# A change to a kernel

A Trainium2 kernel in Tile for eight cores. Each change is traced through the code before it is run; then its result is given, and at the end why.

## The inputs

From the reference program:

~~~python
kernel_name = 'mk_conv_preact_d2_conv_nchw384_ef7619'
~~~

The reference program's inputs, by name, type and shape, before any split over the cores:

~~~text
x: bfloat16 [8, 384, 32, 32]
L0_conv_ln_w: bfloat16 [384]
L0_conv_ln_b: bfloat16 [384]
L0_conv_in_proj_w: bfloat16 [1536, 384]
L0_conv_conv_w: bfloat16 [768, 3]
L0_conv_conv_b: bfloat16 [768]
L0_conv_x_proj_w: bfloat16 [56, 768]
L0_conv_dt_proj_w: bfloat16 [768, 24]
L0_conv_dt_proj_b: bfloat16 [768]
L0_conv_A_log: bfloat16 [768, 16]
L0_conv_D: bfloat16 [768]
L0_conv_out_proj_w: bfloat16 [384, 768]
L0_conv_mlp_w1: bfloat16 [1536, 384]
L0_conv_mlp_b1: bfloat16 [1536]
L0_conv_mlp_w2: bfloat16 [384, 1536]
L0_conv_mlp_b2: bfloat16 [384]
L1_conv_gate_w: bfloat16 [384, 4]
L1_conv_gate_b: bfloat16 [4]
L1_conv_w1: bfloat16 [4, 384, 384]
L1_conv_b1: bfloat16 [4, 384]
L1_conv_w2: bfloat16 [4, 384, 384]
L1_conv_b2: bfloat16 [4, 384]
~~~

## The kernel

This version passes the check below. Parts that the changes do not touch are left out, as marked.

~~~python
# ... lines 1 to 4 stand in the diff
F32 = mybir.dt.float32
BF = mybir.dt.bfloat16
AF = mybir.ActivationFunctionType
ALU = mybir.AluOpType
AX = mybir.AxisListType
ET = mybir.EngineType
P = 128
CT = 3
DB = 6
NS = 16
HT = 12
L = 1024
TC = 512
NB = TC // P
def input_shard_spec():
    return {"x": (("core_a", "core_b", "hbm"), None, None, None)}
def kernel(tc, ins, outs):
    nc = tc.nc
    out = outs[0]
    with ExitStack() as es:
        es.enter_context(nc.allow_low_precision(reason="bf16 operands"))
        es.enter_context(nc.allow_non_contiguous_dma(reason="small parameter loads"))
        K = Kern(tc, ins, out, es)
        with tc.manual_schedule(engines={ET.PE, ET.Activation, ET.DVE, ET.Pool, ET.SP}):
            K.run()
class Kern:
    def __init__(self, tc, ins, out, es):
        self.tc, self.nc, self.ins, self.out, self.es = tc, tc.nc, ins, out, es
        self.cp = es.enter_context(tc.tile_pool(name="cp", bufs=1))
        self.ps = es.enter_context(tc.tile_pool(name="ps", bufs=1, space=bass.MemoryType.PSUM))
        self.dram = es.enter_context(tc.tile_pool(name="dr", bufs=1, space=bass.MemoryType.DRAM))
    def c(self, shape, dt, name, tag=None, bufs=1):
        return self.cp.tile(shape, dt, name=name, tag=tag or name, bufs=bufs)
    def g(self, dt=F32, tag="g", shape=None):
        n = 512 if dt == F32 else 1024
        bufs = {"g": 3, "b": 3, "y": 2}[tag]
        t = self.ps.tile([P, n], dt, name="ps" + tag, tag=tag, bufs=bufs)
        return t
    def act(self, out, in_, func, bias=0.0, scale=1.0):
        return self.nc.scalar.activation(out, in_, func, bias=bias, scale=scale)
    def transpose_units(self, nat, nblk_in, ncols, dst, pin=P):
        nc = self.nc
        units = []
        for k in range(ncols // P):
            for j0 in range(0, nblk_in, 8):
                jn = min(8, nblk_in - j0)
                def unit(k=k, j0=j0, jn=jn):
                    ps = self.g(BF)
                    for j in range(jn):
                        nc.tensor.transpose(
                            ps[:, j * P:(j + 1) * P], nat[:, j0 + j, k * P:(k + 1) * P], self.ident[:]
                        )
                    self.act(dst[:, k, j0 * P:(j0 + jn) * P], ps[:, 0:jn * P], AF.Copy)
                units.append(unit)
        return units
# ... lines 60 to 86 stand in the diff
        for name, n in (
            ("L0_conv_ln_w", 3), ("L0_conv_ln_b", 3), ("L0_conv_conv_b", 6), ("L0_conv_dt_proj_b", 6),
            ("L0_conv_D", 6), ("L0_conv_mlp_b1", 12), ("L0_conv_mlp_b2", 3), ("L1_conv_b1", 12),
        ):
            src = ins[name]
            if len(src.shape) == 2:
# ... lines 93 to 120 stand in the diff
        self.ones = self.c([P, P], BF, "ones")
        nc.gpsimd.memset(self.ones[:], 1.0)
        self.ident = self.c([P, P], BF, "ident")
        nc.gpsimd.affine_select(
            self.ident[:], self.ones[:], pattern=[[1, P]], compare_op=ALU.is_equal, fill=0.0,
            base=0, channel_multiplier=-1,
# ... lines 127 to 133 stand in the diff
        def col(name):
# ... lines 135 to 146 stand in the diff
        nc.vector.tensor_copy(self.w_x[:, :, 0:24], pxv[:, :, 0:24])
# ... lines 148 to 160 stand in the diff
        nc.gpsimd.affine_select(
            self.dconv[:].rearrange("p j k q -> p (j k) q"),
            cwf[:].rearrange("p j k -> p (j k)").unsqueeze(2).to_broadcast([P, DB * 3, P]),
            pattern=[[0, DB * 3], [1, P]], compare_op=ALU.is_equal, fill=0.0, base=0, channel_multiplier=-1,
        )
        self.dskip = self.c([P, DB, P], BF, "dskip")
        rD = self.vec_at["L0_conv_D"]
        nc.gpsimd.affine_select(
# ... lines 169 to 177 stand in the diff
        for k in range(CT):
            nc.vector.bn_aggr(mv[:, k, :], stats[:, k, :, :])
# ... lines 180 to 195 stand in the diff
        nc.vector.tensor_scalar(var[:], var[:], 0.0, 1e-5, op0=ALU.max, op1=ALU.add)
        sc = self.c([P, CT], F32, nm + "sc")
        self.act(sc[:], var[:], AF.Ln)
        self.act(sc[:], sc[:], AF.Exp, scale=-0.5)
        sh = self.c([P, CT], F32, nm + "sh")
        nc.vector.scalar_tensor_tensor(
# ... lines 202 to 245 stand in the diff
                ps[:], lhsT=w[:, k, col0:col0 + P], rhs=self.xn[:, k, ch * TC:(ch + 1) * TC],
# ... lines 247 to 254 stand in the diff
                pss = []
                for j in range(j0, j0 + 3):
                    ps = self.g()
                    self.mm3(ps, self.w_in, (DB + j) * P, ch)
                    pss.append(ps)
                for j, ps in zip(range(j0, j0 + 3), pss):
                    zs = self.c([P, TC], BF, "zs", tag="zs", bufs=8)
                    self.act(zs[:], ps[:], AF.Silu)
# ... lines 263 to 272 stand in the diff
            def unit(j0=j0):
                for j in range(j0, j0 + 3):
                    ps = self.g()
                    self.mm3(ps, self.w_in, j * P, ch)
                    xm = self.c([P, TC + 2], BF, "xm", tag="xm", bufs=3)
                    nc.gpsimd.tensor_copy(xm[:, 0:2], self.xtail[:, j, :])
                    self.act(xm[:, 2:TC + 2], ps[:], AF.Copy)
                    nc.gpsimd.tensor_copy(self.xtail[:, j, :], xm[:, TC:TC + 2])
                    xms[j] = xm
            units.append(unit)
            def unit(j0=j0):
                pss = []
                for j in range(j0, j0 + 3):
                    ps = self.g()
                    for k in range(3):
                        nc.tensor.matmul(
                            ps[:], lhsT=self.dconv[:, j, k, :], rhs=xms[j][:, k:k + TC], start=(k == 0), stop=(k == 2)
                        )
                    pss.append(ps)
                for j, ps in zip(range(j0, j0 + 3), pss):
                    xc = self.c([P, TC], BF, "xc", tag="xc", bufs=9)
# ... lines 294 to 322 stand in the diff
                for j in range(j0, j0 + 3):
                    ps = self.g()
                    nc.tensor.matmul(
                        ps[:], lhsT=self.w_dt[:, j * P:(j + 1) * P], rhs=self.dbc[0:24, :], start=True, stop=True
                    )
                    pss.append(ps)
                us = []
                for j, ps in zip(range(j0, j0 + 3), pss):
# ... lines 331 to 338 stand in the diff
            def unit(j0=j0):
                for j, u in zip(range(j0, j0 + 3), self.us):
                    pt = self.g(BF)
                    for tb in range(NB):
                        nc.tensor.transpose(pt[:, tb * P:(tb + 1) * P], u[:, tb * P:(tb + 1) * P], self.ident[:])
                    uT = self.c([P, NB, P], BF, "uT", tag="uT", bufs=8)
# ... lines 345 to 352 stand in the diff
        n4 = slice(q * 4, q * 4 + 4)
        dg = self.c([P, NB, 4, P], BF, "dg", tag="dg", bufs=5)
        for tb in range(NB):
            nc.gpsimd.affine_select(
                dg[:, tb, :, :], self.bt[:, tb, n4].unsqueeze(2).to_broadcast([P, 4, P]),
                pattern=[[0, 4], [1, P]], compare_op=ALU.is_equal, fill=0.0, base=0, channel_multiplier=-1,
# ... lines 359 to 365 stand in the diff
        units = []
        self.w_out = self.c([P, DB, 384], BF, "w_out")
        units += self.transpose_units(self.nat_out, CT, 768, self.w_out)
        def stage(name, src, J, cols, tag, box):
            def load():
                nat = self.c([P, J, cols], BF, "nat", tag="nat", bufs=2)
                nc.sync.dma_start(out=nat[:], in_=src)
                box.append(nat)
            return load
        def later(name, src, J, cols, tag):
            box = []
            us = [stage(name, src, J, cols, tag, box)]
            def mk(i):
                def unit():
                    if len(box) == 1:
                        w = self.c([P, cols // P, J * P], BF, name, tag=tag)
                        setattr(self, name, w)
                        box.append(self.transpose_units(box[0], J, cols, w))
                    box[1][i]()
                return unit
            n = (cols // P) * ((J + 7) // 8)
            return us + [mk(i) for i in range(n)]
        units += later("w_m1", ins["L0_conv_mlp_w1"].rearrange("(j p) c -> p j c", p=P), HT, 384, "w_m1")
        units += later("w_m2", ins["L0_conv_mlp_w2"].rearrange("(j p) c -> p j c", p=P), CT, HT * P, "w_m2")
        self.moe_units = later(
# ... lines 391 to 405 stand in the diff
            self.act(t[:], self.dt[ch, db][:], AF.Exp, scale=self.A[:, db, n:n + 1])
# ... lines 407 to 424 stand in the diff
            for tb in range(NB):
                nc.tensor.matmul(
                    pb[:, tb * P:(tb + 1) * P], lhsT=self.uT[ch, db][:, tb, :], rhs=self.diag[ch, q][:, tb, i, :],
                    start=True, stop=True,
                )
            if n % 2 == 0:
                h2 = self.c([P, 2, TC], BF, "h2", tag="h2", bufs=4)
            init = 0.0 if ch == 0 else self.state[:, db, n:n + 1]
            nc.vector.tensor_tensor_scan(
# ... lines 434 to 460 stand in the diff
        if n == 1:
            yp = self.g(tag="y")
            yps[ch, db] = yp
            nc.tensor.matmul(yp[:], lhsT=self.dskip[:, db, :], rhs=self.xc[ch, db][:], start=True, stop=False)
        yp = yps[ch, db]
        for i in range(2):
            nc.tensor.matmul(yp[:], lhsT=self.ident[:], rhs=hc[:, i, :], start=False, stop=(n == NS - 1 and i == 1))
        if n == NS - 1:
            yg = self.c([P, TC], BF, "yg", tag="yg", bufs=6)
            nc.vector.tensor_tensor(yg[:], yp[:], self.zs[ch, db][:], op=ALU.mult)
            self.yg[ch, db] = yg
    def mlp_units(self, ch, tags=("g",)):
        nc = self.nc
        s = slice(ch * TC, (ch + 1) * TC)
        units = []
# ... lines 476 to 493 stand in the diff
                    box[h0 // 6] = self.c([P, 6, TC], BF, "hid", tag="nat", bufs=2)
                pss = []
                for h in range(h0, h0 + 3):
                    ps = self.g()
                    for k in range(CT):
                        nc.tensor.matmul(
                            ps[:], lhsT=self.w_m1[:, k, h * P:(h + 1) * P], rhs=box["t1"][:, k, :],
                            start=(k == 0), stop=(k == CT - 1),
                        )
                    pss.append(ps)
                for h, ps in zip(range(h0, h0 + 3), pss):
                    self.act(box[h // 6][:, h % 6, :], ps[:], AF.Gelu, bias=self.v["L0_conv_mlp_b1"](h))
            units.append(unit)
        for k in range(CT):
            def unit(k=k):
                ps = self.g()
                for h in range(HT):
                    nc.tensor.matmul(
                        ps[:], lhsT=self.w_m2[:, h, k * P:(k + 1) * P], rhs=box[h // 6][:, h % 6, :],
                        start=(h == 0), stop=(h == HT - 1),
                    )
                nc.vector.scalar_tensor_tensor(
                    self.xt[:, k, s], ps[:], self.v["L0_conv_mlp_b2"](k), self.xt[:, k, s], op0=ALU.add, op1=ALU.add
                )
                nc.vector.bn_stats(self.st2[:, k, ch, :], self.xt[:, k, s])
            units.append(unit)
        return units
    def tail(self):
        nc, tc = self.nc, self.tc
        for u in self.mlp_units(1):
            u()
        nc.scalar.preload_act_table_set("natural_log_exp_and_others")
        sc, sh = self.gn_affine(self.st2, "g2")
        xn = self.xn
        for k in range(CT):
            nc.vector.tensor_scalar(
                xn[:, k, :], self.xt[:, k, :], sc[:, k:k + 1], sh[:, k:k + 1], op0=ALU.mult, op1=ALU.add
            )
        NT = L // P
        pg = self.g()
        for tb in range(NT):
            for k in range(CT):
                nc.tensor.matmul(
                    pg[:, tb * 4:tb * 4 + 4], lhsT=xn[:, k, tb * P:(tb + 1) * P], rhs=self.gw[:, k, :],
                    start=(k == 0), stop=False,
                )
            nc.tensor.matmul(pg[:, tb * 4:tb * 4 + 4], lhsT=self.ones[0:1, :], rhs=self.gb[:], start=False, stop=True)
        t3 = lambda nm: self.c([P, NT, 4], F32, nm)
        t2 = lambda nm: self.c([P, NT], F32, nm)
        bc = lambda a: a[:].unsqueeze(2).to_broadcast([P, NT, 4])
        sco, m = t3("sco"), t2("gmx")
        pgv = pg[:, 0:NT * 4].rearrange("p (t e) -> p t e", e=4)
        nc.vector.reduce_max(m[:], pgv, axis=AX.X)
        nc.vector.tensor_tensor(sco[:], pgv, bc(m), op=ALU.subtract)
        self.act(sco[:], sco[:], AF.Exp)
# ... lines 549 to 551 left out
        nc.vector.tensor_tensor(sco[:], sco[:], bc(sm), op=ALU.mult)
# ... lines 553 to 558 left out
        for i in range(2):
            nc.vector.reduce_max(v[i][:], sco[:], axis=AX.X)
            nc.vector.tensor_tensor(key[:], sco[:], bc(v[i]), op=ALU.is_equal)
            nc.vector.tensor_tensor(key[:], key[:], rank[:], op=ALU.mult)
            nc.vector.reduce_max(km[:], key[:], axis=AX.X)
            nc.vector.tensor_tensor(oh[:, :, i, :], key[:], bc(km), op=ALU.is_equal)
            if i == 0:
                nc.vector.scalar_tensor_tensor(
                    sco[:], oh[:, :, 0, :], -4.0, sco[:], op0=ALU.mult, op1=ALU.add
                )
        w1 = t2("w1")
        nc.vector.tensor_tensor(w1[:], v[1][:], v[0][:], op=ALU.subtract)
        self.act(w1[:], w1[:], AF.Exp)
        nc.vector.tensor_scalar(w1[:], w1[:], 1.0, None, op0=ALU.add)
# ... lines 573 to 582 left out
        with tc.collective(replica_groups=[list(range(8))], shared_outs=[allf[:]], sems=1) as cc:
# ... lines 584 to 592 left out
        pd = self.c([P, 4], F32, "pd")
        nc.vector.tensor_tensor(pd[:], pf[:, 0:4], p1[:], op=ALU.subtract)
        cT = self.c([P, NT, 4], BF, "cT")
        tmp = t3("ctmp")
        nc.vector.tensor_tensor(tmp[:], bc(w1), pd[:].unsqueeze(1).to_broadcast([P, NT, 4]), op=ALU.mult)
        nc.vector.tensor_tensor(cT[:], tmp[:], p1[:].unsqueeze(1).to_broadcast([P, NT, 4]), op=ALU.add)
        ce = self.c([4, L], BF, "ce", tag="dA", bufs=7)
        w1bc = self.c([P, L], BF, "w1bc", tag="dA", bufs=7)
        for h in range(2):
            pc = self.g()
            pw = self.g()
            for i in range(4):
                tb = h * 4 + i
                nc.tensor.matmul(pc[0:4, i * P:(i + 1) * P], lhsT=cT[:, tb, :], rhs=self.ident[:], start=True, stop=True)
                nc.tensor.matmul(
                    pw[:, i * P:(i + 1) * P], lhsT=w1b[:, tb:tb + 1].to_broadcast([P, P]), rhs=self.ident[:],
# ... lines 609 to 613 left out
        for e in range(4):
            t = self.c([P, L], BF, "cbc%d" % e, tag="cb", bufs=5)
            nc.vector.tensor_scalar(t[:], w1bc[:], pd[:, e:e + 1], p1[:, e:e + 1], op0=ALU.mult, op1=ALU.add)
            cbc.append(t)
        res = self.xt
        for h in range(2):
            s = slice(h * 512, (h + 1) * 512)
            hd = []
            for e in range(4):
                t = self.c([P, CT, 512], BF, "hd", tag="dg", bufs=5)
                hd.append(t)
                for d in range(CT):
                    ps = self.g()
                    for k in range(CT):
                        nc.tensor.matmul(
                            ps[:], lhsT=self.w_e1[:, k, (e * CT + d) * P:(e * CT + d + 1) * P], rhs=xn[:, k, s],
                            start=(k == 0), stop=(k == CT - 1),
                        )
                    self.act(t[:, d, :], ps[:], AF.Relu, bias=self.v["L1_conv_b1"](e * CT + d))
                    nc.vector.tensor_tensor(t[:, d, :], t[:, d, :], cbc[e][:, s], op=ALU.mult)
            for k in range(CT):
                ps = self.g(tag="b")
                nc.tensor.matmul(ps[:], lhsT=self.b2[:, k * P:(k + 1) * P], rhs=ce[:, s], start=True, stop=False)
# ... lines 637 to 643 left out
        for h in range(2):
            for k in range(CT):
                every = self.c([P, 8, 512], BF, "every", tag="nat", bufs=2)
                with tc.collective(replica_groups=[list(range(8))], shared_outs=[every[:]], sems=1) as cc:
# ... lines 648 to 657 left out
~~~

## The check

Each version is built for the chip and then run in the instruction-level simulator with its race detector on. The run must end, and the outputs must be finite and agree with the reference within bounds. A version can fail by a data race, a semaphore race, a deadlock, NaN or inf, wrong values, a read of memory that it has not written, or a refusal by the build. The simulator fills memory that was never written with NaN and refuses most reads of bytes that still belong to an earlier tile. Tile gives a tile its slot at its first write; tiles of one tag take their slots in the order in which the code first writes them, while other ready work may be reordered; a deadlock over slots is found when the kernel is built.

## Change 1, to the kernel above

~~~diff
--- before.py
+++ after.py
@@ -1,4 +1,5 @@
 from contextlib import ExitStack
+import ml_dtypes
 import numpy as np
 import concourse.bass as bass
 from concourse import mybir
@@ -60,27 +61,24 @@
     def run(self):
         self.load()
         self.params()
-        self.groupnorm_layernorm()
-        for u in self.prologue_units(0, z=False):
-            u()
-        z0 = self.z_units(0)
-        side0 = z0 + self.late_units() + self.prologue_units(1, z=True)
-        self.scan_all(side0)
+        sc, sh = self.groupnorm1()
+        self.layernorm0(sc, sh)
+        self.first_chunk(sc, sh)
+        self.scan_all()
         self.tail()
     def load(self):
         nc, ins = self.nc, self.ins
         self.xt = self.c([P, CT, L], BF, "xt")
         xv = ins["x"][0].rearrange("(k p) h w -> p k (h w)", p=P)
         for k in range(CT):
-            nc.sync.dma_start(out=self.xt[:, k, :], in_=xv[:, k, :])
+            (nc.sync, nc.scalar, nc.sync)[k].dma_start(out=self.xt[:, k, :], in_=xv[:, k, :])
+        grp = (np.arange(384)[:, None] // 12 == np.arange(384)[None, :] // 12)
+        gt = nc.inline_tensor(np.ascontiguousarray(grp.astype(ml_dtypes.bfloat16)), name="grpmat")
+        self.gmat = self.c([P, CT, 384], BF, "gmat")
+        nc.scalar.dma_start(out=self.gmat[:], in_=gt[:, :].rearrange("(k p) c -> p k c", p=P))
         self.nat_in = self.c([P, HT, 384], BF, "nat_in", tag="nat", bufs=2)
-        nc.scalar.dma_start(
-            out=self.nat_in[:], in_=ins["L0_conv_in_proj_w"].rearrange("(j p) c -> p j c", p=P)
-        )
-        grp = (np.arange(384)[:, None] // 12 == np.arange(384)[None, :] // 12) / 12.0
-        gt = nc.inline_tensor(np.ascontiguousarray(grp.astype(np.float32)), name="grpmat")
-        self.gmat = self.c([P, CT, 384], F32, "gmat")
-        nc.sync.dma_start(out=self.gmat[:], in_=gt[:, :].rearrange("(k p) c -> p k c", p=P))
+        wv = ins["L0_conv_in_proj_w"].rearrange("(j p) c -> p j c", p=P)
+        nc.sync.dma_start(out=self.nat_in[:, 0:6, :], in_=wv[:, 0:6, :])
         self.rows = self.c([64, P], BF, "rows")
         r = 0
         self.vec_at = {}
@@ -93,28 +91,29 @@
                 src = src.rearrange("e (k p) -> (e k) p", p=P)
             else:
                 src = src.rearrange("(k p) -> k p", p=P)
-            nc.sync.dma_start(out=self.rows[r:r + n, :], in_=src)
+            (nc.sync if r % 2 else nc.scalar).dma_start(out=self.rows[r:r + n, :], in_=src)
             self.vec_at[name] = r
             r += n
         self.nrows = r
         self.cw = self.c([P, DB, 3], BF, "cw")
-        nc.sync.dma_start(out=self.cw[:], in_=ins["L0_conv_conv_w"].rearrange("(j p) k -> p j k", p=P))
+        nc.gpsimd.dma_start(out=self.cw[:], in_=ins["L0_conv_conv_w"].rearrange("(j p) k -> p j k", p=P))
         self.nat_x = self.c([56, DB * P], BF, "nat_x")
-        nc.sync.dma_start(out=self.nat_x[:], in_=ins["L0_conv_x_proj_w"][:, :])
+        nc.gpsimd.dma_start(out=self.nat_x[:], in_=ins["L0_conv_x_proj_w"][:, :])
         self.nat_dt = self.c([P, DB, 24], BF, "nat_dt")
-        nc.sync.dma_start(out=self.nat_dt[:], in_=ins["L0_conv_dt_proj_w"].rearrange("(j p) r -> p j r", p=P))
+        nc.gpsimd.dma_start(out=self.nat_dt[:], in_=ins["L0_conv_dt_proj_w"].rearrange("(j p) r -> p j r", p=P))
         self.alog = self.c([P, DB, NS], BF, "alog")
-        nc.sync.dma_start(out=self.alog[:], in_=ins["L0_conv_A_log"].rearrange("(j p) n -> p j n", p=P))
+        nc.gpsimd.dma_start(out=self.alog[:], in_=ins["L0_conv_A_log"].rearrange("(j p) n -> p j n", p=P))
+        nc.sync.dma_start(out=self.nat_in[:, 6:12, :], in_=wv[:, 6:12, :])
         self.gw = self.c([P, CT, 4], BF, "gw")
+        self.gb = self.c([1, 4], BF, "gb")
+        self.b2 = self.c([4, 384], BF, "b2")
+        self.nat_out = self.c([P, CT, 768], BF, "nat_out", tag="nat", bufs=2)
+    def late_loads(self):
+        nc, ins = self.nc, self.ins
+        nc.sync.dma_start(out=self.nat_out[:], in_=ins["L0_conv_out_proj_w"].rearrange("(j p) d -> p j d", p=P))
         nc.sync.dma_start(out=self.gw[:], in_=ins["L1_conv_gate_w"].rearrange("(k p) e -> p k e", p=P))
-        self.gb = self.c([1, 4], BF, "gb")
         nc.sync.dma_start(out=self.gb[:], in_=ins["L1_conv_gate_b"].rearrange("(a e) -> a e", a=1))
-        self.b2 = self.c([4, 384], BF, "b2")
         nc.sync.dma_start(out=self.b2[:], in_=ins["L1_conv_b2"][:, :])
-        self.nat_out = self.c([P, CT, 768], BF, "nat_out", tag="nat", bufs=2)
-        nc.sync.dma_start(
-            out=self.nat_out[:], in_=ins["L0_conv_out_proj_w"].rearrange("(j p) d -> p j d", p=P)
-        )
     def params(self):
         nc = self.nc
         nc.scalar.preload_act_table_set("natural_log_exp_and_others")
@@ -127,7 +126,30 @@
         )
         self.inv_c = self.c([P, P], BF, "inv_c")
         nc.gpsimd.memset(self.inv_c[:], 1.0 / P)
-        pv = self.g(BF)
+        self.eps = self.c([P, 1], F32, "eps")
+        nc.gpsimd.memset(self.eps[:], 1e-5)
+        self.w_x = self.c([P, DB, 64], BF, "w_x")
+        nc.gpsimd.memset(self.w_x[:], 0.0)
+        self.xtail = self.c([P, DB, 2], BF, "xtail")
+        nc.gpsimd.memset(self.xtail[:], 0.0)
+        self.state = self.c([P, DB, NS], BF, "state")
+        self.st1 = self.c([P, CT, 2, 6], F32, "st1")
+        for k in range(CT):
+            for h in range(2):
+                nc.vector.bn_stats(self.st1[:, k, h, :], self.xt[:, k, h * 512:(h + 1) * 512])
+        self.w_in = self.c([P, CT, HT * P], BF, "w_in", tag="w_in")
+        for k in range(CT):
+            self.w_in_unit(k, 0)
+    def w_in_unit(self, k, half):
+        ps = self.g(BF, tag=("g", "b")[half])
+        for j in range(6):
+            self.nc.tensor.transpose(
+                ps[:, j * P:(j + 1) * P], self.nat_in[:, half * 6 + j, k * P:(k + 1) * P], self.ident[:]
+            )
+        self.act(self.w_in[:, k, half * 768:half * 768 + 768], ps[:, 0:768], AF.Copy)
+    def params2(self):
+        nc = self.nc
+        pv = self.g(BF, tag="y")
         nc.tensor.transpose(pv[:, 0:self.nrows], self.rows[0:self.nrows, :], self.ident[0:self.nrows, 0:self.nrows])
         self.vec = self.c([P, 64], F32, "vec")
         nc.vector.tensor_copy(self.vec[:, 0:self.nrows], pv[:, 0:self.nrows])
@@ -135,12 +157,7 @@
             r = self.vec_at[name]
             return lambda k: self.vec[:, r + k:r + k + 1]
         self.v = {n: col(n) for n in self.vec_at}
-        self.w_in = self.c([P, CT, HT * P], BF, "w_in", tag="w_in")
-        for u in self.transpose_units(self.nat_in, HT, 384, self.w_in):
-            u()
-        self.w_x = self.c([P, DB, 64], BF, "w_x")
-        nc.gpsimd.memset(self.w_x[:], 0.0)
-        px = self.g(BF)
+        px = self.g(BF, tag="y")
         for j in range(DB):
             nc.tensor.transpose(px[:, j * 56:(j + 1) * 56], self.nat_x[:, j * P:(j + 1) * P], self.ident[0:56, 0:56])
         pxv = px[:, 0:DB * 56].rearrange("p (j r) -> p j r", j=DB)
@@ -148,13 +165,13 @@
         nc.vector.tensor_copy(self.w_x[:, :, 48:64], pxv[:, :, 24:40])
         nc.vector.tensor_copy(self.w_x[:, :, 32:48], pxv[:, :, 40:56])
         self.w_dt = self.c([24, DB * P], BF, "w_dt")
-        pd = self.g(BF)
+        pd = self.g(BF, tag="y")
         for j in range(DB):
             nc.tensor.transpose(pd[0:24, j * P:(j + 1) * P], self.nat_dt[:, j, :], self.ident[:])
         nc.vector.tensor_copy(self.w_dt[:], pd[0:24, 0:DB * P])
         self.A = self.c([P, DB, NS], F32, "A")
         self.act(self.A[:], self.alog[:], AF.Exp)
-        nc.vector.tensor_scalar(self.A[:], self.A[:], -1.0, None, op0=ALU.mult)
+        nc.gpsimd.tensor_scalar(self.A[:], self.A[:], -1.0, None, op0=ALU.mult)
         self.dconv = self.c([P, DB, 3, P], BF, "dconv")
         cwf = self.c([P, DB, 3], F32, "cwf")
         nc.gpsimd.tensor_copy(cwf[:], self.cw[:])
@@ -169,9 +186,6 @@
             self.dskip[:], self.vec[:, rD:rD + DB].unsqueeze(2).to_broadcast([P, DB, P]),
             pattern=[[0, DB], [1, P]], compare_op=ALU.is_equal, fill=0.0, base=0, channel_multiplier=-1,
         )
-        self.xtail = self.c([P, DB, 2], BF, "xtail")
-        nc.vector.memset(self.xtail[:], 0.0)
-        self.state = self.c([P, DB, NS], BF, "state")
     def gn_affine(self, stats, nm):
         nc = self.nc
         mv = self.c([P, CT, 2], F32, nm + "mv")
@@ -180,16 +194,21 @@
         sq = self.c([P, CT, 1], F32, nm + "sq")
         nc.vector.tensor_tensor(sq[:], mv[:, :, 0:1], mv[:, :, 0:1], op=ALU.mult)
         nc.vector.tensor_tensor(mv[:, :, 1:2], mv[:, :, 1:2], sq[:], op=ALU.add)
-        pg = self.g()
+        mh = self.c([P, CT, 2, 2], BF, nm + "mh")
+        nc.vector.tensor_copy(mh[:, :, 0, :], mv[:])
+        nc.vector.tensor_tensor(mh[:, :, 1, :], mv[:], mh[:, :, 0, :], op=ALU.subtract)
+        pg = self.g(tag="y")
         for ko in range(CT):
-            ks = [k for k in range(CT) if abs(k - ko) <= 1]
-            for i, k in enumerate(ks):
+            ks = [(k, i) for k in range(CT) if abs(k - ko) <= 1 for i in range(2)]
+            for i, (k, part) in enumerate(ks):
                 nc.tensor.matmul(
-                    pg[:, ko * 2:ko * 2 + 2], lhsT=self.gmat[:, k, ko * P:(ko + 1) * P], rhs=mv[:, k, :],
+                    pg[:, ko * 2:ko * 2 + 2], lhsT=self.gmat[:, k, ko * P:(ko + 1) * P], rhs=mh[:, k, part, :],
                     start=(i == 0), stop=(i == len(ks) - 1),
                 )
         gm = self.c([P, CT, 2], F32, nm + "gm")
-        nc.vector.tensor_copy(gm[:], pg[:, 0:CT * 2].rearrange("p (k s) -> p k s", s=2))
+        nc.vector.tensor_scalar(
+            gm[:], pg[:, 0:CT * 2].rearrange("p (k s) -> p k s", s=2), 1.0 / 12.0, None, op0=ALU.mult
+        )
         nc.vector.tensor_tensor(sq[:], gm[:, :, 0:1], gm[:, :, 0:1], op=ALU.mult)
         var = self.c([P, CT], F32, nm + "var")
         nc.vector.tensor_tensor(var[:].unsqueeze(2), gm[:, :, 1:2], sq[:], op=ALU.subtract)
@@ -202,44 +221,128 @@
             sh[:].unsqueeze(2), gm[:, :, 0:1], -1.0, sc[:].unsqueeze(2), op0=ALU.mult, op1=ALU.mult
         )
         return sc, sh
-    def groupnorm_layernorm(self):
-        nc = self.nc
-        st = self.c([P, CT, 2, 6], F32, "st1")
-        for k in range(CT):
-            for h in range(2):
-                nc.vector.bn_stats(st[:, k, h, :], self.xt[:, k, h * 512:(h + 1) * 512])
-        sc, sh = self.gn_affine(st, "g1")
+    def groupnorm1(self):
+        r = self.gn_affine(self.st1, "g1")
         self.xn = self.c([P, CT, L], BF, "xn")
+        return r
+    def ln_norm(self, h, sc, sh):
+        s = slice(h * 512, (h + 1) * 512)
+        for k in range(CT):
+            self.nc.vector.tensor_scalar(
+                self.xn[:, k, s], self.xt[:, k, s], sc[:, k:k + 1], sh[:, k:k + 1], op0=ALU.mult, op1=ALU.add
+            )
+        pm = self.g(tag="y")
+        for k in range(CT):
+            self.nc.tensor.matmul(pm[:], lhsT=self.inv_c[:], rhs=self.xn[:, k, s], start=(k == 0), stop=(k == 2))
+        return pm
+    def ln_center(self, h, k, pm, sq, pool):
+        s = slice(h * 512, (h + 1) * 512)
+        d = self.c([P, 512], BF, "lnd", tag="yg", bufs=6)
+        self.nc.vector.scalar_tensor_tensor(
+            d[:], pm[:], -1.0 / 3.0, self.xn[:, k, s], op0=ALU.mult, op1=ALU.add
+        )
+        if pool:
+            self.nc.gpsimd.tensor_tensor(sq[:, k, :], d[:], d[:], op=ALU.mult)
+        else:
+            self.act(sq[:, k, :], d[:], AF.Square)
+        return d
+    def ln_rstd(self, sq):
+        pe = self.g(tag="y")
+        for k in range(CT):
+            self.nc.tensor.matmul(pe[:], lhsT=self.inv_c[:], rhs=sq[:, k, :], start=(k == 0), stop=(k == 2))
+        v = self.c([P, 512], F32, "lnv", tag="dA", bufs=7)
+        self.act(v[:], pe[:], AF.Ln, bias=self.eps[:], scale=1.0 / 3.0)
+        rs = self.c([P, 512], BF, "lnr", tag="yg", bufs=6)
+        self.act(rs[:], v[:], AF.Exp, scale=-0.5)
+        return rs
+    def ln_out(self, h, ds, rs):
+        s = slice(h * 512, (h + 1) * 512)
+        nc = self.nc
+        for k in range(CT):
+            nc.vector.tensor_tensor(ds[k][:], ds[k][:], rs[:], op=ALU.mult)
+        for k in range(CT):
+            nc.vector.tensor_scalar(
+                self.xn[:, k, s], ds[k][:], self.v["L0_conv_ln_w"](k), self.v["L0_conv_ln_b"](k),
+                op0=ALU.mult, op1=ALU.add,
+            )
+    def layernorm0(self, sc, sh):
         sq = self.c([P, CT, 512], BF, "xsq", tag="scr", bufs=1)
-        for h in range(2):
-            s = slice(h * 512, (h + 1) * 512)
-            for k in range(CT):
-                nc.vector.tensor_scalar(
-                    self.xn[:, k, s], self.xt[:, k, s], sc[:, k:k + 1], sh[:, k:k + 1], op0=ALU.mult, op1=ALU.add
+        pm = self.ln_norm(0, sc, sh)
+        ds = [self.ln_center(0, k, pm, sq, False) for k in range(CT)]
+        rs = self.ln_rstd(sq)
+        self.params2()
+        self.ln_out(0, ds, rs)
+    def first_chunk(self, sc, sh):
+        nc = self.nc
+        self.xc, self.dt, self.uT, self.diag, self.Cb, self.zs, self.cd, self.bt = ({} for _ in range(8))
+        xms, ds1 = [], []
+        sq1 = self.c([P, CT, 512], BF, "xsq", tag="scr", bufs=1)
+        for j in range(DB):
+            ps = self.g(tag=("g", "b")[j // 3])
+            self.mm3(ps, self.w_in, j * P, 0)
+            if j == 0:
+                pm1 = self.ln_norm(1, sc, sh)
+            if j % 2 == 0:
+                ds1.append(self.ln_center(1, j // 2, pm1, sq1, True))
+            xm = self.c([P, TC + 2], BF, "xm0", tag="xm", bufs=3) if j < 3 else self.c([P, TC + 2], BF, "xm0", tag="u", bufs=3)
+            nc.gpsimd.tensor_copy(xm[:, 0:2], self.xtail[:, j, :])
+            if j % 2:
+                nc.vector.tensor_copy(xm[:, 2:TC + 2], ps[:])
+            else:
+                self.act(xm[:, 2:TC + 2], ps[:], AF.Copy)
+            nc.gpsimd.tensor_copy(self.xtail[:, j, :], xm[:, TC:TC + 2])
+            xms.append(xm)
+        rs1 = self.ln_rstd(sq1)
+        for j in range(DB):
+            ps = self.g(tag=("g", "b")[j // 3])
+            for k in range(3):
+                nc.tensor.matmul(ps[:], lhsT=self.dconv[:, j, k, :], rhs=xms[j][:, k:k + TC], start=(k == 0), stop=(k == 2))
+            xc = self.c([P, TC], BF, "xc", tag="xc", bufs=9)
+            self.act(xc[:], ps[:], AF.Silu, bias=self.v["L0_conv_conv_b"](j))
+            self.xc[0, j] = xc
+        self.dbc_unit(0, evac=nc.vector.tensor_copy)
+        self.ln_out(1, ds1, rs1)
+        for j in range(DB):
+            ps = self.g(tag=("g", "b")[j // 3])
+            nc.tensor.matmul(ps[:], lhsT=self.w_dt[:, j * P:(j + 1) * P], rhs=self.dbc[0:24, :], start=True, stop=True)
+            dt = self.c([P, TC], BF, "dt", tag="dt", bufs=8)
+            self.act(dt[:], ps[:], AF.Softplus, bias=self.v["L0_conv_dt_proj_b"](j))
+            self.dt[0, j] = dt
+        for j in range(DB):
+            u = self.c([P, TC + 2], BF, "u", tag="u", bufs=3)
+            nc.vector.tensor_tensor(u[:, 0:TC], self.dt[0, j][:], self.xc[0, j][:], op=ALU.mult)
+            pt = self.g(BF, tag="y")
+            for tb in range(NB):
+                nc.tensor.transpose(pt[:, tb * P:(tb + 1) * P], u[:, tb * P:(tb + 1) * P], self.ident[:])
+            uT = self.c([P, NB, P], BF, "uT", tag="uT", bufs=8)
+            nc.vector.tensor_copy(uT[:], pt[:, 0:NB * P].rearrange("p (t d) -> p t d", t=NB))
+            self.uT[0, j] = uT
+            if j == 0:
+                for q in range(4):
+                    self.bc_group(0, q)
+    def dbc_unit(self, ch, evac):
+        nc = self.nc
+        ps = self.g(tag="y" if ch == 0 else "g")
+        for j in range(DB):
+            nc.tensor.matmul(
+                ps[0:48, :], lhsT=self.w_x[:, j, 0:48], rhs=self.xc[ch, j][:], start=(j == 0), stop=(j == DB - 1)
+            )
+        dbc = self.c([48, TC], BF, "dbc", tag="dbc", bufs=1)
+        evac(dbc[:], ps[0:48, :])
+        self.dbc = dbc
+        cd = self.dram.tile([NS, TC], BF, name="cd%d" % ch)
+        nc.sync.dma_start(out=cd[:, :], in_=dbc[32:48, :])
+        self.cd[ch] = cd
+        pb = self.g(tag="y" if ch == 0 else "g")
+        for tb in range(NB):
+            for j in range(DB):
+                nc.tensor.matmul(
+                    pb[:, tb * NS:(tb + 1) * NS], lhsT=self.xc[ch, j][:, tb * P:(tb + 1) * P],
+                    rhs=self.w_x[:, j, 48:64], start=(j == 0), stop=(j == DB - 1),
                 )
-                nc.gpsimd.tensor_tensor(sq[:, k, :], self.xn[:, k, s], self.xn[:, k, s], op=ALU.mult)
-            pm, pe = self.g(), self.g()
-            for k in range(CT):
-                nc.tensor.matmul(pm[:], lhsT=self.inv_c[:], rhs=self.xn[:, k, s], start=(k == 0), stop=(k == 2))
-            for k in range(CT):
-                nc.tensor.matmul(pe[:], lhsT=self.inv_c[:], rhs=sq[:, k, :], start=(k == 0), stop=(k == 2))
-            m = self.c([P, 512], F32, "lnm", tag="dA", bufs=7)
-            self.act(m[:], pm[:], AF.Copy, scale=1.0 / 3.0)
-            v = self.c([P, 512], F32, "lnv", tag="dA", bufs=7)
-            nc.vector.tensor_tensor(v[:], m[:], m[:], op=ALU.mult)
-            nc.vector.scalar_tensor_tensor(v[:], pe[:], 1.0 / 3.0, v[:], op0=ALU.mult, op1=ALU.subtract)
-            nc.vector.tensor_scalar(v[:], v[:], 0.0, 1e-5, op0=ALU.max, op1=ALU.add)
-            self.act(v[:], v[:], AF.Ln)
-            rs = self.c([P, 512], BF, "lnr", tag="yg", bufs=6)
-            self.act(rs[:], v[:], AF.Exp, scale=-0.5)
-            for k in range(CT):
-                d = self.c([P, 512], BF, "lnd", tag="yg", bufs=6)
-                nc.vector.tensor_tensor(d[:], self.xn[:, k, s], m[:], op=ALU.subtract)
-                nc.vector.tensor_tensor(d[:], d[:], rs[:], op=ALU.mult)
-                nc.vector.tensor_scalar(
-                    self.xn[:, k, s], d[:], self.v["L0_conv_ln_w"](k), self.v["L0_conv_ln_b"](k),
-                    op0=ALU.mult, op1=ALU.add,
-                )
+        bt = self.c([P, NB, NS], F32, "bt", tag="bt", bufs=1)
+        evac(bt[:], pb[:, 0:NB * NS].rearrange("p (t n) -> p t n", t=NB))
+        self.bt = bt
     def mm3(self, ps, w, col0, ch):
         for k in range(CT):
             self.nc.tensor.matmul(
@@ -247,8 +350,6 @@
                 start=(k == 0), stop=(k == CT - 1),
             )
     def z_units(self, ch):
-        if not hasattr(self, "zs"):
-            self.zs = {}
         units = []
         for j0 in (0, 3):
             def unit(j0=j0):
@@ -263,10 +364,8 @@
                     self.zs[ch, j] = zs
             units.append(unit)
         return units
-    def prologue_units(self, ch, z):
-        nc = self.nc
-        if not hasattr(self, "xc"):
-            self.xc, self.dt, self.uT, self.diag, self.Cb = {}, {}, {}, {}, {}
+    def prologue_units(self, ch):
+        nc = self.nc
         units = []
         xms = {}
         for j0 in (0, 3):
@@ -294,29 +393,7 @@
                     self.act(xc[:], ps[:], AF.Silu, bias=self.v["L0_conv_conv_b"](j))
                     self.xc[ch, j] = xc
             units.append(unit)
-        def unit():
-            ps = self.g()
-            for j in range(DB):
-                nc.tensor.matmul(
-                    ps[0:48, :], lhsT=self.w_x[:, j, 0:48], rhs=self.xc[ch, j][:], start=(j == 0), stop=(j == DB - 1)
-                )
-            dbc = self.c([48, TC], BF, "dbc", tag="dbc", bufs=1)
-            self.act(dbc[:], ps[0:48, :], AF.Copy)
-            self.dbc = dbc
-            cd = self.dram.tile([NS, TC], BF, name="cd%d" % ch)
-            nc.sync.dma_start(out=cd[:, :], in_=dbc[32:48, :])
-            self.cd = cd
-            pb = self.g()
-            for tb in range(NB):
-                for j in range(DB):
-                    nc.tensor.matmul(
-                        pb[:, tb * NS:(tb + 1) * NS], lhsT=self.xc[ch, j][:, tb * P:(tb + 1) * P],
-                        rhs=self.w_x[:, j, 48:64], start=(j == 0), stop=(j == DB - 1),
-                    )
-            bt = self.c([P, NB, NS], F32, "bt", tag="bt", bufs=1)
-            self.act(bt[:], pb[:, 0:NB * NS].rearrange("p (t n) -> p t n", t=NB), AF.Copy)
-            self.bt = bt
-        units.append(unit)
+        units.append(lambda: self.dbc_unit(ch, lambda o, i: self.act(o, i, AF.Copy)))
         for j0 in (0, 3):
             def unit(j0=j0):
                 pss = []
@@ -331,8 +408,8 @@
                     dt = self.c([P, TC], BF, "dt", tag="dt", bufs=8)
                     self.act(dt[:], ps[:], AF.Softplus, bias=self.v["L0_conv_dt_proj_b"](j))
                     self.dt[ch, j] = dt
-                    u = self.c([P, TC], BF, "u", tag="u", bufs=3)
-                    nc.gpsimd.tensor_tensor(u[:], dt[:], self.xc[ch, j][:], op=ALU.mult)
+                    u = self.c([P, TC + 2], BF, "u", tag="u", bufs=3)
+                    nc.gpsimd.tensor_tensor(u[:, 0:TC], dt[:], self.xc[ch, j][:], op=ALU.mult)
                     us.append(u)
                 self.us = us
             units.append(unit)
@@ -345,8 +422,6 @@
                     self.act(uT[:], pt[:, 0:NB * P].rearrange("p (t d) -> p t d", t=NB), AF.Copy)
                     self.uT[ch, j] = uT
             units.append(unit)
-            if j0 == 0 and z:
-                units += self.z_units(ch)
         return units
     def bc_group(self, ch, q):
         nc = self.nc
@@ -359,7 +434,7 @@
             )
         self.diag[ch, q] = dg
         cb = self.c([P, 4, TC], BF, "cb", tag="cb", bufs=5)
-        nc.sync.dma_start(out=cb[:], in_=self.cd[n4, :].partition_broadcast(P))
+        nc.sync.dma_start(out=cb[:], in_=self.cd[ch][n4, :].partition_broadcast(P))
         self.Cb[ch, q] = cb
     def late_units(self):
         nc, ins = self.nc, self.ins
@@ -391,15 +466,48 @@
             "w_e1", ins["L1_conv_w1"].rearrange("e (j p) c -> p (e j) c", p=P), HT, 384, "w_in"
         ) + later("w_e2", ins["L1_conv_w2"].rearrange("e (j p) c -> p (e j) c", p=P), HT, 384, "w_e2")
         return units
-    def scan_all(self, side0):
-        nc = self.nc
-        for q in range(4):
-            self.bc_group(0, q)
+    def plan(self):
+        at = {}
+        def put(s, u):
+            at.setdefault(s, []).append(u)
+        put(1, self.late_loads)
+        for k in range(CT):
+            put(2 + k, lambda k=k: self.w_in_unit_b(k))
+        z0, z1 = self.z_units(0), self.z_units(1)
+        put(6, z0[0]); put(9, z0[1])
+        pr = self.prologue_units(1)
+        for s, u in zip((12, 15, 40, 44, 48, 52, 56, 70, 76), pr):
+            put(s, u)
+        put(61, z1[0]); put(82, z1[1])
+        put(60, lambda: self.bc_group(1, 0))
+        put(84, lambda: self.bc_group(1, 1))
+        put(88, lambda: self.bc_group(1, 2))
+        put(92, lambda: self.bc_group(1, 3))
+        late = self.late_units()
+        def spread(units, a, b):
+            free = [s for s in range(a, b) if s not in at and s - 1 not in at]
+            assert len(free) >= len(units), (len(free), len(units))
+            for i, u in enumerate(units):
+                put(free[i * len(free) // len(units)], u)
+        spread(late, 17, 96)
+        mlp = self.mlp_units(0)
+        for s, u in zip((103, 105, 107, 110, 115, 120, 125, 130, 132, 134), mlp):
+            put(s, u)
+        spread(self.moe_units, 136, 190)
+        return at
+    def w_in_unit_b(self, k):
+        ps = self.g(BF)
+        for j in range(6):
+            self.nc.tensor.transpose(ps[:, j * P:(j + 1) * P], self.nat_in[:, 6 + j, k * P:(k + 1) * P], self.ident[:])
+        self.act(self.w_in[:, k, 768:1536], ps[:, 0:768], AF.Copy)
+    def scan_all(self):
+        nc = self.nc
         steps = [(ch, db, n) for ch in range(2) for db in range(DB) for n in range(NS)]
         LEAD = 5
         dA = {}
         yps = {}
         pend = []
+        copies = []
         def emit_exp(s):
             ch, db, n = steps[s]
             t = self.c([P, TC], F32, "dA", tag="dA", bufs=7)
@@ -407,18 +515,11 @@
             dA[s] = t
         for s in range(LEAD):
             emit_exp(s)
-        side = list(side0)
         h2 = None
         self.yg = {}
+        at = self.plan()
         for s, (ch, db, n) in enumerate(steps):
-            if s == 96:
-                while side:
-                    side.pop(0)()
-                side = self.mlp_units(0) + self.moe_units
             if s + LEAD < len(steps):
-                if s + LEAD == 96:
-                    while side:
-                        side.pop(0)()
                 emit_exp(s + LEAD)
             q, i = n // 4, n % 4
             pb = self.g(tag="b")
@@ -434,27 +535,22 @@
                 h2[:, n % 2, :], dA.pop(s)[:], pb[:], initial=init, op0=ALU.mult, op1=ALU.add
             )
             if n % 2 == 1:
-                if ch == 0:
-                    nc.gpsimd.tensor_copy(self.state[:, db, n - 1:n + 1], h2[:, :, TC - 1])
                 hc = self.c([P, 2, TC], BF, "hc", tag="hc", bufs=3)
                 nc.gpsimd.tensor_tensor(
                     hc[:], h2[:], self.Cb[ch, q][:, i - 1:i + 1, :], op=ALU.mult
                 )
                 pend.append((s, ch, db, n, hc))
+                if ch == 0:
+                    copies.append((s, db, n, h2))
+            while copies and copies[0][0] <= s - 4:
+                _, cdb, cn, hh = copies.pop(0)
+                self.act(self.state[:, cdb, cn - 1:cn + 1], hh[:, :, TC - 1], AF.Copy)
             while pend and (pend[0][0] <= s - 4):
                 self.sum_pair(pend.pop(0), yps)
-            if s % 2 == 1 and side and not 96 <= s < 104:
-                side.pop(0)()
-            if ch == 0 and db == DB - 1 and n % 4 == 3:
-                while side and self.needs_bc(side):
-                    side.pop(0)()
-                self.bc_group(1, q)
+            for u in at.get(s, ()):
+                u()
         for p in pend:
             self.sum_pair(p, yps)
-        while side:
-            side.pop(0)()
-    def needs_bc(self, side):
-        return True
     def sum_pair(self, item, yps):
         nc = self.nc
         s, ch, db, n, hc = item
@@ -476,18 +572,18 @@
         if not hasattr(self, "st2"):
             self.st2 = self.c([P, CT, 2, 6], F32, "st2")
         box = {}
-        def unit():
-            t1 = self.c([P, CT, TC], BF, "t1", tag="scr", bufs=1)
-            box["t1"] = t1
-            for k in range(CT):
+        for k in range(CT):
+            def unit(k=k):
+                if k == 0:
+                    box["t1"] = self.c([P, CT, TC], BF, "t1", tag="scr", bufs=1)
                 ps = self.g()
                 for db in range(DB):
                     nc.tensor.matmul(
                         ps[:], lhsT=self.w_out[:, db, k * P:(k + 1) * P], rhs=self.yg[ch, db][:],
                         start=(db == 0), stop=(db == DB - 1),
                     )
-                self.act(t1[:, k, :], ps[:], AF.Copy)
-        units.append(unit)
+                self.act(box["t1"][:, k, :], ps[:], AF.Copy)
+            units.append(unit)
         for h0 in range(0, HT, 3):
             def unit(h0=h0):
                 if h0 % 6 == 0:
~~~

### Trace

1. Hunks in order.
 - Import of `ml_dtypes`.
 - `run`: new call order, side list gone.
 - `load`: queues changed, `gmat` becomes BF of 0/1, `nat_in` arrives in two halves, and four loads move to `late_loads`.
 - `params`: adds `eps`, `w_x` and `xtail` memsets, `st1` stats, and the first half of `w_in`. `params2` uses PSUM tag "y", and `A` is negated on Pool.
 - `gn_affine`: hi/lo split `mh`, scale 1/12.
 - Layernorm split into pieces, plus the new `first_chunk` and `dbc_unit`.
 - `z_units`/`prologue_units`: dicts and z parts removed, `u` widened to TC+2.
 - `bc_group`: `self.cd[ch]`.
 - `plan`, `w_in_unit_b`, `scan_all`: fixed slots; state copy moves from Pool to ACT, delayed.
 - `mlp_units`: first unit becomes three.

2. Space. `gmat` goes from 3·384·4 = 4608 to 2304 bytes. Additions are `eps`, two `mh` of 24 bytes, and 4 bytes per `u` slot before padding. SBUF shrinks. PSUM stays 3+3+2 = 8 banks.

3. Groupnorm. Is the value kept? `mh[:, :, 0, :]` is bf16(mv) and part 1 is the residue. The matmul sums both with an exact 0/1 matrix, and `1.0 / 12.0` follows. Shapes: lhsT [128,128], rhs [128,2], both BF. Each ko group starts and stops before the next one begins in that bank, so a later `first_mm` clears only finished groups. The values agree to about 16 mantissa bits.

4. Layernorm arithmetic. `pm` is the channel sum/128, so `-1.0 / 3.0` times it plus xn gives the centred value. `pe` times 1/3 plus `eps` is the variance plus 1e-5, then Ln and Exp(-0.5). `ln_center` on DVE has one PSUM input and one SBUF input, and the Trainium skill allows one tensor input from PSUM. The Pool square takes only SBUF tiles `d` and `sq`. Legal.

5. Who writes before the first read? `self.v` is set in `params2`, which `layernorm0` calls before `ln_out(0, ds, rs)`. `w_x` is zeroed in `params` and filled in `params2`. `w_in` columns 0..767 come from `w_in_unit(k, 0)`, and `first_chunk` uses `j * P` ≤ 640, up to 767. Columns 768..1535 come from steps 2, 3, 4; the z unit reading `(DB + j) * P` first runs at step 6. Closed by `put(2 + k, ...)`. `nat_in[:, 6:12, :]` is loaded in `load`.

6. PSUM "y", two slots, order: pg, pm0, pe0, pv, px, pd, pm1, pe1, dbc ps, pb, six pt. pv waits for pm0, whose three readers are already issued; px waits for pe0, read by the Ln before `params2`. dbc's ps waits for pm1, last read at j=4; pb waits for pe1, read by the Ln in `ln_rstd(sq1)`. Is there a cycle over engines? PE waits at pe1 for Pool's sq1[2]. Pool stands behind the `xtail` copy of j=3, which waits for the DVE copy of ps j=3, fed by an earlier matmul. DVE's j=4 centre follows that copy. Every wait points backwards in code, so no cycle.

7. Slots "yg" (6): ds0×3, rs0, ds1×3, rs1. The seventh takes a slot of ds0 or rs0, all finished in `ln_out(0)` before `first_chunk`. The eighth takes another of these. "scr" (1): sq1's first write waits for pe0's matmuls, issued earlier. "xm"/"u": j=3..5 use "u"; the first three later `u` tiles need the conv matmuls of j=3..5, issued in a loop before, and the other three need the transposes of the first three, issued before them.

8. Does `self.bt` as a dict break `bc_group`? `dbc_unit` ends with `self.bt = bt`, before `bc_group(0, q)` at j=0 of the u loop. All four ch-0 calls run there, so the single "bt" slot is free for chunk 1 at step 48. `cd[0]` likewise has its reads issued.

9. Plan counts. `prologue_units(1)`: 4 + 1 + 4 = 9 units, nine slots. The mlp: 3 + 4 + 3 = 10 units, ten slots. late: 6 + 7 + 13 = 26. Free steps in 17..95: 79 minus 25 taken or following a taken one = 54, so the assert holds and the last index is 25·54//26 = 51. moe: 14 units in 54 steps. No unit is dropped by `zip`.

10. Slots in chunk 1.
 - "xc" (9): steps 15 and 44 write numbers 7..9 and 10..12. The latter need xc(0,0..2), whose dskip matmul for db=2 (s=33) is emitted at 37.
 - "dt" (8): step 52 needs dt(0,0), last exp at s=10; step 70 needs up to dt(0,3), last exp at s=58.
 - "uT" (8): step 76 needs uT(0,3), last matmul at s=63.
 - "zs" (8): step 61 needs zs(0,0), read at s=19; step 82 needs up to zs(0,3), read at 63+4 = 67.
 - "dg"/"cb" (5): step 60 uses the fifth slot. Step 84 needs q=0 of db=5, last used at s=83; 88 needs 87; 92 needs 91. The side units run after each step's own work. Step 96 finds q=0 ready.

11. "nat" (2): nat_in, nat_out, w_m1, w_m2, hid×2, e1, e2, hid×2, `every`×6. nat_out is written at step 1 in the free slot; nat_in's last read is step 4, and w_m1's load falls after six transposes from step 17 on. w_m2 takes nat_out's slot after those transposes. hid begins at 110, past the late units (≤95); the moe loads begin at 136, past the last hid read at 134. `w_e1` reuses "w_in" after z1 at 82.

12. State copy. Can h2's four slots run out? The pair ending at s=1 is copied at s=5; held then are the pairs at 1, 3 and 5, and the next tile comes at 6. ACT's copy depends on scan s-4, whose exp ACT issued earlier. The last ch-0 pair (s=95) is copied at 99; `state[:, 5, 14]` is first read at 190. The first read of `state[:, 0, 0]` is s=96, long after its copy. All ordered through Tile dependencies.

13. mlp at 103 needs yg(0,5): its pair ends at 95 and pops at 99. yg(1,0) comes at 111+4 = 115, after the t1 units at 103, 105, 107 read the old slots. The tail's `gn_affine` takes "y" after all `yp` are evacuated.

14. Queues: cw, nat_x, nat_dt and alog move to the Pool queue with the same dtypes as before, a plain copy. The Pool cwf copy waits through Tile for the DMA. The build's acceptance of a bf16 `inline_tensor` is not shown by any line.

15. No fault was found. The riskiest new access is the reuse of "dg"/"cb" at steps 84, 88, 92, closed by the last uses at 83, 87, 91 preceding them in code. The forecast is that the version ends with right values.

Verdict before the run: it passes the check (chance of passing: 86 in 100).

### Result

The version passed the check.

## Why change 1 passed

A near version deadlocked:

~~~text
concourse.bass_interp.DeadlockException: Deadlock detected!
Tile hid_2504 (needed by I-2517, InstActivation from kernel.py::45) is waiting for a slot of tag 'nat' of pool 'cp' (bufs=2); all of that tag's slots are held by hid_2326, nat_2303.
Tile psg_2562 (needed by I-2563, InstMatmult from kernel.py::55) is waiting for a slot of tag 'g' of pool 'ps' (bufs=3); all of that tag's slots are held by psg_2505, psg_2509, psg_2513.
If the tiles on a line above must be live at the same time, raise bufs= for their tag or give some of them another tag.
[cut]
~~~

From that version to this one:

~~~diff
--- before.py
+++ after.py
@@ -492,7 +492,7 @@
         spread(late, 17, 96)
         mlp = self.mlp_units(0)
-        for s, u in zip((104, 107, 110, 114, 120, 126, 132, 140, 145, 150), mlp):
+        for s, u in zip((103, 105, 107, 110, 115, 120, 125, 130, 132, 134), mlp):
             put(s, u)
-        spread(self.moe_units, 112, 186)
+        spread(self.moe_units, 136, 190)
         return at
     def w_in_unit_b(self, k):
~~~

The easiest place to break is the tag "nat" with two slots. After the four weight tiles, `mlp_units(0)` writes two `hid` tiles there and `moe_units` loads two more. What keeps it right is `spread(self.moe_units, 136, 190)` with `mlp` ending at 134: both `hid` tiles are read only by the output units at 130, 132 and 134, all before the first load at 136.

In the near version the spread began at 112, so the first load was issued there. The first `hid` came at 114 and the second was due at 126. By then only two of the six transposes of that loaded tile stood earlier in the code (118, 124).

The message shows the rest: `hid_2504` waits while `hid_2326` and `nat_2303` hold "nat". `psg_2562` is first written at line 55, the transpose in `transpose_units`, and waits for a "g" slot. The numbers give its holders: `psg_2505`, `psg_2509` and `psg_2513` follow `hid_2504` with room for three matmuls each, and I-2517 comes next, so they are the three hidden matmul results that the blocked activations must read. The rule comes from the message and the code's write order: a later tile cannot take a slot whose release waits for work that lies behind that tile's first write.

On a chip. No chip run of this version is shown, and a pass in the simulator leaves that open.

The trace in hindsight. The forecast was right. Step 11 decided it: the moe loads "begin at 136, past the last hid read at 134", which are the numbers that differ from the deadlocking version. Recounted: hidden units at 110, 115, 120 and 125, output units at 130, 132 and 134, 14 moe units over 54 free steps. Step 15 ranked the reuse of "dg" and "cb" first; the near version shows that "nat" was the tag that had deadlocked, and step 11 had closed it. Counted in steps, "dg" and "cb" do have the smaller margin, one step (83 to 84) against two (134 to 136). The pass settles the doubt in step 14 about a bf16 `inline_tensor` for this builder.

To carry over. When side units are placed at fixed steps and two groups share a pool tag, list each tile's first write and last read by step; no later tile of the tag may need a slot whose last reader is issued after it and waits, directly or through another tag's slots, for work behind it.
